# A change to a kernel

A Trainium2 kernel in raw Bass. Each change is traced through the code before it is run; then its result is given, and at the end why.

## The inputs

From the reference program:

~~~python
kernel_name = 'mk_prb_d1_jaxref_r4_77c3dc'
_drawn_inputs = setup_inputs
def setup_inputs(seed: int=0):
    np.random.seed(seed)
    _w = jnp.asarray
    def _L0_attn_setup():
        import jax, jax.numpy as jnp
        import numpy as np
        B, S, DIN, DIM = (1, 1024, 256, 256)
        NH, NKV = (16, 4)
        HD = DIM // NH
        GS = NH // NKV
        key = jax.random.key(seed)
        ks = jax.random.split(key, 5)
        def w(k, shape, fan_in):
            return jax.random.normal(k, shape, jnp.float32) * fan_in ** (-0.5)
        return {'x': jax.random.normal(ks[0], (B, S, DIN), jnp.float32), 'wq': w(ks[1], (DIM, DIN), DIN), 'wk': w(ks[2], (NKV * HD, DIN), DIN), 'wv': w(ks[3], (NKV * HD, DIN), DIN), 'wo': w(ks[4], (DIM, DIM), DIM)}
    _L0_attn_in = _L0_attn_setup()
    def _L0_ffn_setup():
        import jax, jax.numpy as jnp
        import numpy as np
        B, N, D = (4, 1024, 256)
        E, S, F = (16, 64, 512)
        DO = 256
        EPS = 1e-05
        def _layernorm(x, g, b):
            mu = jnp.mean(x, axis=-1, keepdims=True)
            var = jnp.mean(jnp.square(x - mu), axis=-1, keepdims=True)
            return (x - mu) * jax.lax.rsqrt(var + EPS) * g + b
        key = jax.random.key(seed)
        ks = jax.random.split(key, 8)
        d = {'x': jax.random.normal(ks[0], (B, N, D), dtype=jnp.float32), 'norm_g': jnp.ones((D,), jnp.float32), 'norm_b': jnp.zeros((D,), jnp.float32), 'slot_g': jnp.ones((D,), jnp.float32), 'slot_b': jnp.zeros((D,), jnp.float32), 'scale': jnp.ones((1,), jnp.float32), 'slot_embeds': jax.random.normal(ks[1], (E, S, D), jnp.float32) / np.sqrt(D), 'Wg': jax.random.normal(ks[2], (E, D, F), jnp.float32) * np.sqrt(2.0 / (D + F)), 'bg': jnp.zeros((E, F), jnp.float32), 'Wu': jax.random.normal(ks[3], (E, D, F), jnp.float32) * np.sqrt(2.0 / (D + F)), 'bu': jnp.zeros((E, F), jnp.float32), 'Wd': jax.random.normal(ks[4], (E, F, DO), jnp.float32) * np.sqrt(2.0 / (F + DO)), 'bd': jnp.zeros((E, DO), jnp.float32)}
        return d
    _L0_ffn_in = _L0_ffn_setup()
    _d = {'L0_attn_x': _L0_attn_in['x'], 'L0_attn_wq': _L0_attn_in['wq'], 'L0_attn_wk': _L0_attn_in['wk'], 'L0_attn_wv': _L0_attn_in['wv'], 'L0_attn_wo': _L0_attn_in['wo'], 'L0_ffn_norm_g': _L0_ffn_in['norm_g'], 'L0_ffn_norm_b': _L0_ffn_in['norm_b'], 'L0_ffn_slot_g': _L0_ffn_in['slot_g'], 'L0_ffn_slot_b': _L0_ffn_in['slot_b'], 'L0_ffn_scale': _L0_ffn_in['scale'], 'L0_ffn_slot_embeds': _L0_ffn_in['slot_embeds'], 'L0_ffn_Wg': _L0_ffn_in['Wg'], 'L0_ffn_bg': _L0_ffn_in['bg'], 'L0_ffn_Wu': _L0_ffn_in['Wu'], 'L0_ffn_bu': _L0_ffn_in['bu'], 'L0_ffn_Wd': _L0_ffn_in['Wd'], 'L0_ffn_bd': _L0_ffn_in['bd']}
    _x0 = _d['L0_attn_x']
    _d['L0_attn_x'] = jax.random.normal(jax.random.fold_in(jax.random.key(seed), 1), (4, 2048, 256), dtype=_x0.dtype)
    del _x0
    return _d
def setup_inputs(seed=0):
    import zlib
    import numpy as np
    out = dict(_drawn_inputs(seed))
    spreads = {'L0_ffn_norm_g': (1.0, 0.2),
     'L0_ffn_norm_b': (0.0, 0.1),
     'L0_ffn_slot_g': (1.0, 0.2),
     'L0_ffn_slot_b': (0.0, 0.1),
     'L0_ffn_bg': (0.0, 0.1),
     'L0_ffn_bu': (0.0, 0.1),
     'L0_ffn_bd': (0.0, 0.1)}
    factors = {}
    for name, (base, spread) in spreads.items():
        noise = np.random.default_rng([zlib.crc32(name.encode()), seed]).standard_normal(out[name].shape)
        drawn = base * np.exp(spread * noise) if base else spread * noise
        out[name] = jnp.asarray(drawn.astype(out[name].dtype))
    for name, factor in factors.items():
        out[name] = (out[name] * factor).astype(out[name].dtype)
    return out
~~~

## The kernel

This version passes the check below. Parts that the changes do not touch are left out, as marked.

~~~python
from contextlib import ExitStack
import concourse.bass as bass
from concourse import mybir
ALU = mybir.AluOpType
ACT = mybir.ActivationFunctionType
AX = mybir.AxisListType
F32 = mybir.dt.float32
BF16 = mybir.dt.bfloat16
F32R = mybir.dt.float32r
RMAX = bass.bass_isa.ReduceOp.max
P = 128
B, S, D = 4, 2048, 256
NH, NKV, HD = 16, 4, 16
GS = NH // NKV
E, SL, F = 16, 64, 512
NS = E * SL
DK = D // P
# ... lines 18 to 20 left out
CH = 512
# ... lines 22 to 24 left out
TPB = S // P
SB = NS // P
Q_PART = (0, 0, 1)
K_PART = (0, 1, 0)
KR = HD * len(Q_PART)
RG = 64
# ... lines 31 to 36 stand in the diff
    def sb(self, name, shape, dt=F32):
        return self.ctx.enter_context(self.nc.sbuf_tensor(f"{self.tag}_{name}", shape, dt))
    def ps(self, name, shape, dt=F32):
        return self.ctx.enter_context(self.nc.psum_tensor(f"{self.tag}_{name}", shape, dt))
    def sem(self, name):
        return self.ctx.enter_context(self.nc.semaphore(f"{self.tag}_{name}"))
def wait_apart(eng, sem, value, passed):
    eng.wait_ge(sem, value)
    eng.sem_inc(passed, 1)
def prepare(nc, w, io):
    with ExitStack() as ctx:
# ... lines 48 to 54 left out
        st, mv, rs = a.sb("st", [P, SB, 6]), a.sb("mv", [P, SB, 2]), a.sb("rs", [P, SB])
        bank = a.ps("bank", [P, 8, 512])
        loaded, zeroed, made = a.sem("loaded"), a.sem("zeroed"), a.sem("made")
        rooted, high = a.sem("rooted"), a.sem("high")
        step, scaled, turned, kept = a.sem("step"), a.sem("scaled"), a.sem("turned"), a.sem("kept")
        ident = w["ident"]
        NLOAD = 13
        jobs = []
        jobs.append(([(wq[:, m, k * P:(k + 1) * P], P, (k * DK + m) * P) for k in range(DK) for m in range(DK)],
                     w["wqT"][:, :, :].rearrange("p k n -> p (k n)"), P))
# ... lines 65 to 71 stand in the diff
                     w["buT"][:, :, :].rearrange("p f e -> p (f e)"), P))
        jobs.append(([(gb[:, :], 2 * DK, 0)], w["gbT"][:, :], P))
        for k in range(DK):
            for h in range(SB // 4):
                jobs.append(([(se[:, 4 * h + j, k * P:(k + 1) * P], P, j * P) for j in range(4)],
                             w["seTh"][:, k, h * 512:(h + 1) * 512], P))
        with nc.Block() as block:
            @block.sync
            def _(sp):
                pm = lambda t: t.rearrange("(m p) d -> p m d", p=P)
                sp.dma_start(wq[:], pm(io["wq"])).then_inc(loaded, 16)
                sp.dma_start(wkv[0:64, :], io["wv"]).then_inc(loaded, 16)
                sp.dma_start(wkv[64:128, :], io["wk"]).then_inc(loaded, 16)
                sp.dma_start(wo[:], pm(io["wo"])).then_inc(loaded, 16)
                sp.dma_start(se[:], pm(io["slot_embeds"].rearrange("e s d -> (e s) d"))).then_inc(loaded, 16)
                sp.dma_start(bgr[:], io["bg"]).then_inc(loaded, 16)
                sp.dma_start(bur[:], io["bu"]).then_inc(loaded, 16)
                for t, v in ((sg, "slot_g"), (sbb, "slot_b")):
                    for h in range(2):
                        sp.dma_start(t[:, h * P:(h + 1) * P],
                                     io[v][h * P:(h + 1) * P].partition_broadcast(P)).then_inc(loaded, 16)
# ... lines 93 to 114 left out
            def _(dve):
# ... lines 116 to 140 left out
                for i, (parts, dest, _) in enumerate(jobs):
                    dve.wait_ge(turned, i + 1)
                    src = bank[:, i % 8, 0:dest.shape[1]]
                    if i == 0:
                        for k in range(DK):
                            for r in range(NRG):
                                ins = nc.vector.tensor_copy(
                                    w["wqT"][:, k, :].rearrange("p (g d r e) -> p r g e d", g=NKV, d=HD, r=NRG)[:, r],
# ... lines 149 to 160 stand in the diff
            def _(pe):
                pe.wait_ge(made, 2)
                pe.wait_ge(loaded, 16 * (NLOAD + 1))
                for i, (parts, dest, _) in enumerate(jobs):
                    if i == 6:
                        pe.wait_ge(scaled, SB)
                    if i >= 8:
                        pe.wait_ge(kept, i - 7)
                    for src, rows, col in parts:
                        last = nc.tensor.transpose(bank[:, i % 8, col:col + rows], src, ident[0:rows, 0:rows])
                    last.then_inc(turned, 1)
def project(nc, w, io, scr):
    with ExitStack() as ctx:
# ... lines 174 to 188 left out
        sem = a.sem
        x_in = [sem(f"x_in{q}") for q in range(2)]
# ... lines 191 to 384 left out
def attend(nc, w, scr):
# ... lines 386 to 449 left out
    before = {e: fills[n - NBANK] for n, e in enumerate(fills) if n >= NBANK}
    turn = {e: n for n, e in enumerate(e for e in fills if e[0] != "s")}
    with ExitStack() as ctx:
# ... lines 453 to 468 left out
        sem = a.sem
# ... lines 470 to 488 left out
        with nc.Block() as block:
            @block.sync
            def _(sp):
                def load(b, g):
                    for j in range(len(Q_PART)):
                        for rg in range(NRG):
                            r = slice(RG * rg + HD * j, RG * rg + HD * (j + 1))
                            if b == 0 and HD * j >= 32:
                                sp.wait_ge(zeroed[g], 2 * NRG)
                            sp.dma_start(qs[r, g].bitcast(F32), scr["q_in"][b, Q_PART[j], g, rg]).then_inc(loaded[g], 16)
                            sp.dma_start(ks[r, g].bitcast(F32), scr["k_in"][b, K_PART[j], g]).then_inc(loaded[g], 16)
                    sp.dma_start(v[:, g].rearrange("p (c t) w -> p c (t w)", c=CPB),
                                 scr["v_in"][b, :, g]).then_inc(loaded[g], 16)
                def load_first(g):
                    load(0, g)
                    for rg in range(NRG):
                        for hl in range(2):
                            row = RG * rg + KR + hl
                            sp.dma_start(ks[row:row + 1, g, :].bitcast(F32),
                                         w["ones"][0:S // 64, :].bitcast(F32)).then_inc(ones_set[g], 16)
# ... lines 509 to 629 left out
            def _(pe):
                for s in ALL_STEPS:
                    for e in program(s):
# ... lines 633 to 645 left out
                        elif e[0] == "x":
# ... lines 647 to 654 left out
                            wd = CH if j < c else (t + 1) * P
                            nc.tensor.matmul(ring[:, bank_of[e], 0:wd], qs[r, g, c, q0:q0 + P],
                                             ks[r, g, j * CH:j * CH + wd], start=True, stop=True).then_inc(mb_ready, 1)
                        elif e[0] == "m":
# ... lines 659 to 661 left out
                            nc.tensor.transpose(ring[0:2 * ROWS, bank_of[e], 0:P],
                                                nml[:].rearrange("p r a x -> p (r a x)").bitcast(F32),
                                                w["ident"][:]).then_inc(mb_ready, 1)
                        elif e[0] == "c":
# ... lines 666 to 668 left out
                            for t in range(TPC):
                                last = nc.tensor.transpose(ring[:, bank_of[e], t * P:(t + 1) * P],
                                                           cT[:, c % 2, t * P:(t + 1) * P], w["ident"][:])
                            last.then_inc(mb_ready, 1)
                        else:
# ... lines 674 to 680 left out
                            for h in range(GS):
                                last = nc.tensor.matmul(acc[VW * h:VW * (h + 1), off:CH], v[:, bg % NKV, kb, :],
# ... lines 683 to 689 stand in the diff
    PHASES = [("L", 0), ("L", 1)]
    for b in range(B):
        PHASES += [("P", b, 0), ("P", b, 1)] + ([("L", b + 2)] if b + 2 < B else [])
    half_of = lambda ph: 2 * ph[1] + ph[2]
    early = lambda b: range(AHEAD) if b + 1 < B else range(0)
    with ExitStack() as ctx:
        a = Alloc(nc, ctx, "dis")
# ... lines 697 to 703 stand in the diff
        rz = a.sb("rz", [P, SB])
        sl = a.sb("sl", [P, HB, D])
        slT = a.sb("slT", [P, HB, DK, P])
        ps = a.ps("ps", [P, 2, 4, 512])
        sem = a.sem
# ... lines 709 to 712 left out
        s_out = sem("s_out")
        (ones_set, yT_high, yT_split, first_high, first_split, lp_ready, lg_ready, nr_ready, cm_done, ca_ready, e1_ready,
         sub_done, d_ready, d_free, rz_ready, sl_ready, slT_ready, slT_kept) = (
            sem(n) for n in ("ones_set", "yT_high", "yT_split", "first_high", "first_split", "lp_ready", "lg_ready",
# ... lines 717 to 719 left out
        with nc.Block() as block:
            @block.sync
            def _(sp):
# ... lines 723 to 736 left out
                def slots_out(ph):
                    _, b, hf = ph
                    for q in range(HB):
                        sp.wait_ge(slT_kept, DK * (half_of(ph) * HB + q + 1))
                        for k in range(DK):
                            sp.dma_start(scr["slot_out"][b, hf * HB + q, k],
                                         slT[:, q, k, :].rearrange("p (e j) -> p e j", e=2)).then_inc(s_out, 16)
# ... lines 744 to 747 left out
                for i, ph in enumerate(PHASES):
                    turned = PHASES[i - 1] if i and PHASES[i - 1][0] == "P" else None
                    if ph[0] == "L":
                        b = ph[1]
                        for t in range(TPB):
                            sp.wait_ge(e1_ready, b * TPB + t + 1)
                            sp.dma_start(scr["e1"][b, t], e1[:, t % 2]).then_inc(e_out[t % 2], 16)
                            if t % TPC == TPC - 1:
                                load_yT(b * CPB + t // TPC + RING)
                            if turned and t == 7:
                                slots_out(turned)
                        sp.dma_start(scr["zr"][b], zr[:, b % 2, :]).then_inc(z_out[b % 2], 16)
                    else:
                        for c in range(CPB):
# ... lines 762 to 768 stand in the diff
                sp.wait_ge(s_out, 16 * DK * SB * B)
            @block.scalar
            def _(act):
# ... lines 772 to 778 stand in the diff
                    if b * TPB + t >= 2:
# ... lines 780 to 786 stand in the diff
                    if x:
                        act.wait_ge(s_out, 16 * DK * HB * x)
                    for q in range(HB):
                        act.wait_ge(slT_ready, x * HB + q + 1)
                        for k in range(DK):
                            nc.scalar.activation(slT[:, q, k, :], ps[:, i % 2, q, k * P:(k + 1) * P], ACT.Identity,
                                                 scale=w["gbT"][:, k:k + 1],
                                                 bias=w["gbT"][:, DK + k:DK + k + 1]).then_inc(slT_kept, 1)
                for i, ph in enumerate(PHASES):
                    turned = PHASES[i - 1] if i and PHASES[i - 1][0] == "P" else None
                    if ph[0] == "L":
                        b = ph[1]
                        if b >= 2:
# ... lines 800 to 806 stand in the diff
                            if b >= 1 and t >= TPB - AHEAD:
                                exp_tile(b - 1, t - (TPB - AHEAD))
                            if turned and t == 5:
                                keep_slots(i - 1, turned)
                        token_exp(b, TPB - 1)
                    else:
                        _, b, hf = ph
                        for t in range(TPB):
                            if hf or t not in early(b):
                                exp_tile(b, hf * TPB + t)
# ... lines 817 to 822 stand in the diff
                    hf, t = divmod(n, TPB)
# ... lines 824 to 830 stand in the diff
                    dve.wait_ge(d_free, TPB * (x + 1))
                    for q in range(HB):
                        s = ph[2] * HB + q
                        nc.vector.reciprocal(rz[:, s:s + 1], ps[:, i % 2, q, D:D + 1]).then_inc(rz_ready, 1)
                    for q in range(HB):
                        s = ph[2] * HB + q
                        dve.wait_ge(rz_ready, x * HB + q + 1)
                        if x:
                            dve.wait_ge(slT_ready, (x - 1) * HB + q + 1)
# ... lines 840 to 843 left out
                nc.vector.tensor_copy(yTh[:, 0], yTl[:, 0].bitcast(F32)).then_inc(first_high, 1)
                dve.wait_ge(first_high, 1)
                nc.vector.tensor_tensor(yTl[:, 0], yTl[:, 0].bitcast(F32), yTh[:, 0].bitcast(F32),
                                        ALU.subtract).then_inc(first_split, 1)
                for i, ph in enumerate(PHASES):
                    turned = PHASES[i - 1] if i and PHASES[i - 1][0] == "P" else None
                    if ph[0] == "L":
                        b = ph[1]
                        if turned:
                            slots(i - 1, turned)
                        for t in range(TPB):
                            n = b * TPB + t
# ... lines 856 to 870 stand in the diff
                    else:
                        _, b, hf = ph
                        for t in range(TPB):
                            if hf or t not in early(b):
                                less_max(b, hf * TPB + t)
                            if turned and t == 7:
                                slots(i - 1, turned)
                slots(len(PHASES) - 1, PHASES[-1])
            @block.gpsimd
            def _(pool):
                def split(n):
                    if 1 <= n < B * CPB:
# ... lines 883 to 886 left out
                        nc.gpsimd.tensor_tensor(yTl[:, q], yTl[:, q].bitcast(F32), yTh[:, q].bitcast(F32),
                                                ALU.subtract).then_inc(yT_split, 1)
                def column_maxes(b):
                    wait_apart(pool, cm_done, TPB * (b + 1), passed)
# ... lines 891 to 902 left out
            def _(pe):
# ... lines 904 to 918 left out
                for i, ph in enumerate(PHASES):
                    turned = PHASES[i - 1] if i and PHASES[i - 1][0] == "P" else None
                    released(i)
                    if ph[0] == "L":
                        b = ph[1]
                        for t in range(TPB):
                            n = b * CPB + t // TPC
                            if t % TPC == 0:
                                if n:
                                    pe.wait_ge(yT_split, n)
                                else:
                                    pe.wait_ge(first_split, 1)
                            if t >= 2:
                                pe.wait_ge(lg_ready, b * TPB + t - 1)
                            for h in range(2):
                                for k in range(DK):
                                    for lhs, rhs in ((yTh, "seTh"), (yTh, "seTl"), (yTl, "seTh")):
                                        last = nc.tensor.matmul(ps[:, i % 2, 2 * (t % 2) + h, :],
# ... lines 937 to 940 left out
                            last.then_inc(lp_ready, 1)
                            if turned and t == 3:
                                turn(i - 1, turned)
                    else:
                        _, b, hf = ph
                        for t in range(TPB):
                            if turned and t == 6:
                                turn(i - 1, turned)
                            m = half_of(ph) * CPB + t // TPC
                            if t % TPC == 0:
                                pe.wait_ge(y_in[m % 2], 16 * (m // 2 + 1))
# ... lines 952 to 973 stand in the diff
        gp = a.ps("gp", [P, FB, B * SL])
# ... lines 975 to 981 stand in the diff
            sem(n) for n in ("gu_ready", "gate_ready", "h_ready", "o_ready", "eo_ready"))
# ... lines 983 to 1015 stand in the diff
            def _(act):
                for e in range(E):
                    for f in range(FB):
                        act.wait_ge(gu_ready, 2 * e + f // 2 + 1)
                        if e >= 2:
                            act.wait_ge(h_ready, FB * (e - 2) + f + 1)
                        nc.scalar.activation(gate[:, e % 2, f, :], gp[:, f, :], ACT.Gelu,
                                             bias=w["bgT"][:, f, e:e + 1]).then_inc(gate_ready, 1)
            @block.vector
            def _(dve):
                def hidden(e):
                    if e >= 2:
                        dve.wait_ge(o_ready, e - 1)
                    for f in range(FB):
                        dve.wait_ge(gate_ready, FB * e + f + 1)
                        nc.vector.scalar_tensor_tensor(out=h[:, e % 2, f, :], in0=up[:, f, :],
                                                       scalar=w["buT"][:, f, e:e + 1], in1=gate[:, e % 2, f, :],
# ... lines 1033 to 1039 stand in the diff
                        nc.vector.tensor_tensor(eo[:, e % 2, r, :], op[:, e % 2, r, :], bd[:, e % NB, :],
                                                ALU.add).then_inc(eo_ready, 1)
                hidden(0)
                for e in range(1, E):
                    hidden(e)
                    output(e - 1)
                output(E - 1)
            @block.tensor
# ... lines 1048 to 1088 stand in the diff
        part = a.sb("part", [P, 2, D])
        o = a.sb("o", [P, 2, D])
# ... lines 1091 to 1121 stand in the diff
            @block.scalar
            def _(act):
                def store(b, t):
# ... lines 1125 to 1133 stand in the diff
                        n = b * TPB + t
                        act.wait_ge(turned, n + 1 + NB)
                        act.wait_ge(m_ready, n + 1)
                        nc.scalar.copy(e1h[:, q].rearrange("p s n -> p (s n)"),
# ... lines 1138 to 1140 left out
                    for t in (TPB - 2, TPB - 1):
                        store(b, t)
                for q in range(2):
# ... lines 1144 to 1149 stand in the diff
                        if t < TPB:
                            q = t % 2
                            dve.wait_ge(turned, n + 1 + NB)
# ... lines 1153 to 1156 left out
                            nc.vector.tensor_tensor(cl[:, q].rearrange("p k n -> p (k n)"), tp[:, q, 2, 0:D],
                                                    ch[:, q].rearrange("p k n -> p (k n)").bitcast(F32),
                                                    ALU.subtract).then_inc(cl_kept, 1)
                            dve.wait_ge(e1h_kept, n + 1)
                            nc.vector.tensor_tensor(e1l[:, q].rearrange("p s n -> p (s n)"),
                                                    tp[:, q, 0:2, :].rearrange("p a n -> p (a n)"),
                                                    e1h[:, q].rearrange("p s n -> p (s n)").bitcast(F32),
                                                    ALU.subtract).then_inc(e1l_kept, 1)
                        if t == 0:
                            dve.wait_ge(z_in, 16 * b + 16)
                            nc.vector.reciprocal(rz[:], zr[:]).then_inc(rz_ready, 1)
                            dve.wait_ge(rz_ready, b + 2)
                        if t > 0:
# ... lines 1170 to 1172 left out
                            dve.wait_ge(x_in[u % NB], 16 * (b * (TPB // NB) + u // NB) + 16)
                            nc.vector.scalar_tensor_tensor(out=part[:, q, :], in0=mp[:, q, 0:D],
                                                           scalar=rz[:, u:u + 1], in1=x[:, u % NB, :], op0=ALU.mult,
                                                           op1=ALU.add).then_inc(part_ready, 1)
                            dve.wait_ge(part_ready, n + 1)
                            dve.wait_ge(out[q], 16 * (b * H2 + u // 2) + 16)
                            nc.vector.tensor_tensor(o[:, q, :], part[:, q, :], mp[:, q, D:2 * D],
# ... lines 1180 to 1197 stand in the diff
                            q = t % 2
                            n = b * TPB + t
                            pe.wait_ge(in_[t % NB], 32 * (b * (TPB // NB) + t // NB) + 32)
                            pe.wait_ge(e1l_kept, n + 1)
                            pe.wait_ge(cl_kept, n + 1)
                            for s in range(SB):
                                nc.tensor.transpose(tp[:, q, s // 4, (s % 4) * P:(s % 4 + 1) * P],
                                                    e1[:, t % NB, s * P:(s + 1) * P], w["ident"][:])
                            for k in range(DK):
                                last = nc.tensor.transpose(tp[:, q, 2, k * P:(k + 1) * P], c[:, t % NB, k * P:(k + 1) * P],
                                                           w["ident"][:])
                            last.then_inc(turned, 1)
                        if t > 0:
# ... lines 1211 to 1216 stand in the diff
                            for k in range(DK):
                                for lhs, rhs in ((ch, woh), (ch, wol), (cl, woh)):
                                    nc.tensor.matmul(mp[:, q, D:2 * D], lhs[:, q, k, :], rhs[:, k, :],
                                                     start=(k == 0 and rhs is woh and lhs is ch),
                                                     stop=(k == DK - 1 and lhs is cl))
                            pe.wait_ge(e1l_kept, n + 3)
                            for s in range(SB):
                                for lhs, rhs in ((e1h, eoh), (e1h, eol), (e1l, eoh)):
                                    last = nc.tensor.matmul(mp[:, q, 0:D], lhs[:, q, s, :], rhs[:, b, s, :],
                                                            start=(s == 0 and rhs is eoh and lhs is e1h),
                                                            stop=(s == SB - 1 and lhs is e1l))
                            last.then_inc(m_ready, 1)
def block_kernel(nc, x, wq, wk, wv, wo, norm_g, norm_b, slot_g, slot_b, scale, slot_embeds,
# ... lines 1230 to 1242 left out
    io = {
        "x": x.rearrange("b (c t p) d -> (b c) p t d", p=P, t=TPC),
        "x_tile": x.rearrange("b (n p) d -> b n p d", p=P),
# ... lines 1246 to 1251 left out
    scr = {
# ... lines 1253 to 1261 left out
        "ctx_in": c_d.rearrange("b (n p) d -> b n p d", p=P),
        "e1": e_d, "zr": z_d,
        "slot_out": s_d.rearrange("(s e) p k (b j) -> b s k p e j", e=2, b=B),
        "slot_in": s_d,
        "eo_out": o_d.rearrange("b (e j) d -> e b j d", e=E),
        "eo_in": o_d.rearrange("b (s p) d -> b p s d", p=P),
    }
# ... lines 1269 to 1275 stand in the diff
        }
        with ExitStack() as early:
            b = Alloc(nc, early, "w")
            w["causal"] = b.sb("causal", [P, CH])
            w["wqT"], w["wkvT"] = b.sb("wqT", [P, DK, D]), b.sb("wkvT", [P, DK, P])
# ... lines 1281 to 1289 stand in the diff
_OUTS = [((B, S, D), 'float32')]
def kernel(**inputs):
# ... lines 1292 to 1308 left out
~~~

## The check

Each version is built for the chip and then run in the instruction-level simulator with its race detector on. The run must end, and the outputs must be finite and agree with the reference within bounds. A version can fail by a data race, a semaphore race, a deadlock, NaN or inf, wrong values, a read of memory that it has not written, or a refusal by the build. The simulator fills memory that was never written with NaN and refuses most reads of bytes that still belong to an earlier tile.

## Change 1, to the kernel above

~~~diff
--- before.py
+++ after.py
@@ -31,6 +31,7 @@
 NRG = P // RG
 HL = GS // NRG
 VW = 32
+NPRE = 4
 class Alloc:
     def __init__(self, nc, ctx, tag):
         self.nc, self.ctx, self.tag = nc, ctx, tag
@@ -65,7 +66,7 @@
         jobs.append(([(wkv[:, k * P:(k + 1) * P], P, k * P) for k in range(DK)],
                      w["wkvT"][:, :, :].rearrange("p k n -> p (k n)"), P))
         jobs.append(([(wo[:, m, k * P:(k + 1) * P], P, (k * DK + m) * P) for k in range(DK) for m in range(DK)],
-                     w["woT"][:, :, :].rearrange("p k n -> p (k n)"), P))
+                     w["woh"][:, :, :].rearrange("p k n -> p (k n)"), P))
         jobs.append(([(bgr[:, f * P:(f + 1) * P], E, f * E) for f in range(F // P)],
                      w["bgT"][:, :, :].rearrange("p f e -> p (f e)"), P))
         jobs.append(([(bur[:, f * P:(f + 1) * P], E, f * E) for f in range(F // P)],
@@ -149,12 +150,13 @@
                                     bank[:, 0, k * D:(k + 1) * D].rearrange("p (g e r d) -> p r g e d", g=NKV, r=NRG,
                                                                             d=HD)[:, r])
                         ins.then_inc(kept, 1)
-                    elif i >= 6:
+                    elif i == 2 or i >= 6:
                         nc.vector.tensor_copy(dest, src).then_inc(high, 1)
-                        dve.wait_ge(high, i - 5)
+                        dve.wait_ge(high, max(1, i - 4))
                         k, h = divmod(i - 6, 2)
-                        nc.vector.tensor_tensor(w["seTl"][:, k, h * 512:(h + 1) * 512], src, dest.bitcast(F32),
-                                                ALU.subtract).then_inc(kept, 1)
+                        low = (w["wol"][:, :, :].rearrange("p k n -> p (k n)") if i == 2 else
+                               w["seTl"][:, k, h * 512:(h + 1) * 512])
+                        nc.vector.tensor_tensor(low, src, dest.bitcast(F32), ALU.subtract).then_inc(kept, 1)
                     else:
                         nc.vector.tensor_copy(dest, src).then_inc(kept, 1)
             @block.tensor
@@ -683,7 +685,7 @@
                                                         pr[:, n % NPR, h, off:CH], start=(n % NU in first),
                                                         stop=(n % NU in final), skip_group_check=True)
                             last.then_inc(pv_done, 1)
-def dispatch(nc, w, scr):
+def dispatch(nc, w, io, scr, pre):
     HB = SB // 2
     RING = 3
     AHEAD = 6
@@ -697,7 +699,7 @@
         passed = a.sem("passed")
         yTh, yTl = a.sb("yTh", [P, RING, DK, CH], F32R), a.sb("yTl", [P, RING, DK, CH], F32R)
         y = a.sb("y", [P, 2, TPC, D + 2])
-        lg = a.sb("lg", [P, 2, TPB, NS])
+        lgs = [pre["lg"], a.sb("lg", [P, TPB, NS])]
         e1 = a.sb("e1", [P, 2, NS])
         nr, zr = a.sb("nr", [P, 2, TPB]), a.sb("zr", [P, 2, TPB])
         cm = a.sb("cm", [P, 2, NS])
@@ -762,7 +764,16 @@
                             load_y(half_of(ph) * CPB + c + 2)
                             if turned and c == 1:
                                 slots_out(turned)
-                slots_out(PHASES[-1])
+                    if ph == ("P", B - 2, 1):
+                        sp.wait_ge(d_free, 2 * TPB * (B - 1))
+                        for e in range(NPRE):
+                            for dst, src in zip(pre["weights"](e), (io["Wg"][e], io["Wu"][e], io["Wd"][e])):
+                                sp.dma_start(dst, src).then_inc(pre["in"][e], 16)
+                sp.wait_ge(s_out, 16 * DK * HB * (2 * B - 1))
+                for q in range(HB):
+                    sp.wait_ge(slT_kept, DK * (HB * (2 * B - 1) + q) + 1)
+                    sp.dma_start(scr["slot_out"][B - 1, HB + q, 0],
+                                 slT[:, q, 0, :].rearrange("p (e j) -> p e j", e=2)).then_inc(s_out, 16)
                 for q in range(2):
                     sp.wait_ge(e_out[q], 16 * B * TPB // 2)
                     sp.wait_ge(z_out[q], 16 * B // 2)
@@ -772,7 +783,7 @@
                 def exp_tile(b, n):
                     hf, t = divmod(n, TPB)
                     act.wait_ge(sub_done, 2 * TPB * b + n + 1)
-                    cols = lg[:, b % 2, t, hf * 512:(hf + 1) * 512]
+                    cols = lgs[b % 2][:, t, hf * 512:(hf + 1) * 512]
                     nc.scalar.activation(cols, cols, ACT.Exp).then_inc(d_ready, 1)
                 def token_exp(b, t):
                     act.wait_ge(nr_ready, b * TPB + t + 1)
@@ -780,7 +791,7 @@
                         act.wait_ge(e_out[t % 2], 16 * ((b * TPB + t) // 2))
                     if t == 0 and b >= 2:
                         act.wait_ge(z_out[b % 2], 16 * (b // 2))
-                    nc.scalar.activation(e1[:, t % 2], lg[:, b % 2, t, :], ACT.Exp, bias=nr[:, b % 2, t:t + 1],
+                    nc.scalar.activation(e1[:, t % 2], lgs[b % 2][:, t, :], ACT.Exp, bias=nr[:, b % 2, t:t + 1],
                                          accum_out=zr[:, b % 2, t:t + 1]).then_inc(e1_ready, 1)
                 def keep_slots(i, ph):
                     x = half_of(ph)
@@ -800,7 +811,7 @@
                             act.wait_ge(d_free, 2 * TPB * (b - 1))
                         for t in range(TPB):
                             act.wait_ge(lp_ready, b * TPB + t + 1)
-                            nc.scalar.copy(lg[:, b % 2, t, :], ps[:, i % 2, 2 * (t % 2):2 * (t % 2) + 2, :]
+                            nc.scalar.copy(lgs[b % 2][:, t, :], ps[:, i % 2, 2 * (t % 2):2 * (t % 2) + 2, :]
                                            .rearrange("p a n -> p (a n)")).then_inc(lg_ready, 1)
                             if t > 0:
                                 token_exp(b, t - 1)
@@ -817,6 +828,10 @@
                             if turned and t == 9:
                                 keep_slots(i - 1, turned)
                 keep_slots(len(PHASES) - 1, PHASES[-1])
+                for q in range(HB):
+                    act.wait_ge(slT_kept, DK * (HB * (2 * B - 1) + q) + 2)
+                    act.dma_start(scr["slot_out"][B - 1, HB + q, 1],
+                                  slT[:, q, 1, :].rearrange("p (e j) -> p e j", e=2)).then_inc(s_out, 16)
             @block.vector
             def _(dve):
                 def less_max(b, n):
@@ -824,7 +839,7 @@
                     h = slice(hf * 512, (hf + 1) * 512)
                     dve.wait_ge(ca_ready, 2 * b + hf + 1)
                     dve.wait_ge(e1_ready, b * TPB + t + 1)
-                    nc.vector.tensor_tensor(lg[:, b % 2, t, h], lg[:, b % 2, t, h], cm[:, b % 2, h],
+                    nc.vector.tensor_tensor(lgs[b % 2][:, t, h], lgs[b % 2][:, t, h], cm[:, b % 2, h],
                                             ALU.subtract).then_inc(sub_done, 1)
                 def slots(i, ph):
                     x = half_of(ph)
@@ -856,15 +871,15 @@
                             dve.wait_ge(lg_ready, n + 1)
                             if b >= 2 and t == 0:
                                 dve.wait_ge(e1_ready, (b - 1) * TPB)
-                            nc.vector.tensor_reduce(nr[:, b % 2, t:t + 1], lg[:, b % 2, t, :], AX.X, ALU.max,
+                            nc.vector.tensor_reduce(nr[:, b % 2, t:t + 1], lgs[b % 2][:, t, :], AX.X, ALU.max,
                                                     negate=True).then_inc(nr_ready, 1)
                             if t == 0:
                                 if b >= 2:
                                     dve.wait_ge(sub_done, 2 * TPB * (b - 1))
-                                nc.vector.tensor_copy(cm[:, b % 2], lg[:, b % 2, t, :]).then_inc(cm_done, 1)
+                                nc.vector.tensor_copy(cm[:, b % 2], lgs[b % 2][:, t, :]).then_inc(cm_done, 1)
                             else:
                                 dve.wait_ge(cm_done, n)
-                                nc.vector.tensor_tensor(cm[:, b % 2], cm[:, b % 2], lg[:, b % 2, t, :],
+                                nc.vector.tensor_tensor(cm[:, b % 2], cm[:, b % 2], lgs[b % 2][:, t, :],
                                                         ALU.max).then_inc(cm_done, 1)
                             if b >= 1 and t >= TPB - AHEAD:
                                 less_max(b - 1, t - (TPB - AHEAD))
@@ -952,22 +967,22 @@
                             pe.wait_ge(d_ready, half_of(ph) * TPB + t + 1)
                             for q in range(HB):
                                 last = nc.tensor.matmul(ps[:, i % 2, q, 0:D + 1],
-                                                        lg[:, b % 2, t, (hf * HB + q) * P:(hf * HB + q + 1) * P],
+                                                        lgs[b % 2][:, t, (hf * HB + q) * P:(hf * HB + q + 1) * P],
                                                         y[:, m % 2, t % TPC, 0:D + 1], start=(t == 0),
                                                         stop=(t == TPB - 1))
                             last.then_inc(d_free, 1)
                 turn(len(PHASES) - 1, PHASES[-1])
-def experts(nc, w, io, scr):
+def experts(nc, w, io, scr, pre, com):
     FB = F // P
     RB = B * SL // P
     NB = 4
-    NGU, NDN = 3, 2
     with ExitStack() as ctx:
         a = Alloc(nc, ctx, "exp")
         wg, wu = a.sb("wg", [P, NB, DK, F]), a.sb("wu", [P, NB, DK, F])
         wd = a.sb("wd", [P, NB, FB, D])
         sl = a.sb("sl", [P, NB, DK, B * SL])
         bd = a.sb("bd", [P, NB, D])
+        weights = lambda e: pre["weights"](e) if e < NPRE else (wg[:, e % NB], wu[:, e % NB], wd[:, e % NB])
         gate = a.sb("gate", [P, 2, FB, B * SL])
         h = a.sb("h", [P, 2, FB, B * SL])
         eo = a.sb("eo", [P, 2, RB, D])
@@ -975,7 +990,9 @@
         up = a.ps("up", [P, FB, B * SL])
         op = a.ps("op", [P, 2, RB, D])
         sem = a.sem
+        sl_in = [sem(f"sl_in{q}") for q in range(NB)]
         gu_in = [sem(f"gu_in{q}") for q in range(NB)]
+        bd_in = [sem(f"bd_in{q}") for q in range(NB)]
         down_in = [sem(f"down_in{q}") for q in range(NB)]
         out = [sem(f"out{q}") for q in range(2)]
         gu_ready, gate_ready, h_ready, o_ready, eo_ready = (
@@ -983,33 +1000,49 @@
         with nc.Block() as block:
             @block.sync
             def _(sp):
-                def load_gu(e):
-                    q = e % NB
+                def load_slots(e):
                     if e >= NB:
                         sp.wait_ge(gu_ready, 2 * (e - NB) + 2)
-                    for dst, src in ((sl[:, q], scr["slot_in"][e]), (wg[:, q], io["Wg"][e]), (wu[:, q], io["Wu"][e])):
-                        sp.dma_start(dst, src).then_inc(gu_in[q], 16)
+                    sp.dma_start(sl[:, e % NB], scr["slot_in"][e]).then_inc(sl_in[e % NB], 16)
+                def load_gu(e):
+                    if NPRE <= e < E:
+                        if e >= NPRE + NB:
+                            sp.wait_ge(gu_ready, 2 * (e - NB) + 2)
+                        for dst, src in ((wg[:, e % NB], io["Wg"][e]), (wu[:, e % NB], io["Wu"][e])):
+                            sp.dma_start(dst, src).then_inc(gu_in[e % NB], 16)
                 def load_down(e):
-                    q = e % NB
+                    if NPRE <= e < E:
+                        if e >= NPRE + NB:
+                            sp.wait_ge(o_ready, e - NB + 1)
+                        sp.dma_start(wd[:, e % NB], io["Wd"][e]).then_inc(down_in[e % NB], 16)
+                def load_bias(e):
                     if e >= NB:
-                        sp.wait_ge(o_ready, e - NB + 1)
                         sp.wait_ge(eo_ready, RB * (e - NB + 1))
-                    for dst, src in ((wd[:, q], io["Wd"][e]), (bd[:, q], io["bd"][e].partition_broadcast(P))):
-                        sp.dma_start(dst, src).then_inc(down_in[q], 16)
+                    sp.dma_start(bd[:, e % NB], io["bd"][e].partition_broadcast(P)).then_inc(bd_in[e % NB], 16)
                 def store(e):
                     sp.wait_ge(eo_ready, RB * (e + 1))
                     for b in range(B):
                         r = slice(SL * (b % 2), SL * (b % 2) + SL)
                         sp.dma_start(scr["eo_out"][e, b], eo[r, e % 2, b // 2, :]).then_inc(out[e % 2], 16)
                 for e in range(NB):
+                    load_slots(e)
+                for e in range(NB):
+                    load_bias(e)
+                for e in range(NPRE, NPRE + NB):
                     load_gu(e)
                     load_down(e)
                 for e in range(E):
                     if e + NB < E:
+                        load_slots(e + NB)
+                    if e >= NPRE:
                         load_gu(e + NB)
                     store(e)
                     if e + NB < E:
+                        load_bias(e + NB)
+                    if e >= NPRE:
                         load_down(e + NB)
+                    if e == E - NB:
+                        com["load_first"](sp)
                 for q in range(2):
                     sp.wait_ge(out[q], 16 * B * (E // 2))
             @block.scalar
@@ -1033,7 +1066,7 @@
                                                        op0=ALU.add, op1=ALU.mult).then_inc(h_ready, 1)
                 def output(e):
                     dve.wait_ge(o_ready, e + 1)
-                    dve.wait_ge(down_in[e % NB], 16 * NDN * (e // NB + 1))
+                    dve.wait_ge(bd_in[e % NB], 16 * (e // NB + 1))
                     if e >= 2:
                         dve.wait_ge(out[e % 2], 16 * B * (e // 2))
                     for r in range(RB):
@@ -1048,41 +1081,56 @@
             def _(pe):
                 def gate_up(e):
                     q = e % NB
-                    pe.wait_ge(gu_in[q], 16 * NGU * (e // NB + 1))
+                    pe.wait_ge(sl_in[q], 16 * (e // NB + 1))
+                    if e < NPRE:
+                        pe.wait_ge(pre["in"][e], 16 * 3)
+                    else:
+                        pe.wait_ge(gu_in[q], 16 * 2 * ((e - NPRE) // NB + 1))
                     for half in range(FB // 2):
                         if e >= 1:
                             pe.wait_ge(h_ready, FB * (e - 1) + 2 * half + 2)
                         for f in (2 * half, 2 * half + 1):
-                            for dst, wt in ((gp, wg), (up, wu)):
+                            for dst, wt in zip((gp, up), weights(e)):
                                 for k in range(DK):
-                                    last = nc.tensor.matmul(dst[:, f, :], wt[:, q, k, f * P:(f + 1) * P], sl[:, q, k, :],
+                                    last = nc.tensor.matmul(dst[:, f, :], wt[:, k, f * P:(f + 1) * P], sl[:, q, k, :],
                                                             start=(k == 0), stop=(k == DK - 1))
                         last.then_inc(gu_ready, 1)
                 def down(e):
-                    pe.wait_ge(down_in[e % NB], 16 * NDN * (e // NB + 1))
+                    if e >= NPRE:
+                        pe.wait_ge(down_in[e % NB], 16 * ((e - NPRE) // NB + 1))
                     pe.wait_ge(h_ready, FB * e + FB)
                     if e >= 2:
                         pe.wait_ge(eo_ready, RB * (e - 1))
                     for r in range(RB):
                         for f in range(FB):
                             last = nc.tensor.matmul(op[:, e % 2, r, :], h[:, e % 2, f, r * P:(r + 1) * P],
-                                                    wd[:, e % NB, f, :], start=(f == 0), stop=(f == FB - 1))
+                                                    weights(e)[2][:, f, :], start=(f == 0), stop=(f == FB - 1))
                     last.then_inc(o_ready, 1)
                 gate_up(0)
                 for e in range(1, E):
                     gate_up(e)
                     down(e - 1)
                 down(E - 1)
-def combine(nc, w, io, scr):
+def combine_inputs(ctx, nc, io, scr, pre):
+    NB = 4
+    a = Alloc(nc, ctx, "com")
+    com = {"e1": pre["e1"], "eo": pre["eo"], "c": a.sb("c", [P, NB, D]), "x": a.sb("x", [P, NB, D]),
+           "in": [a.sem(f"in{q}") for q in range(NB)], "x_in": [a.sem(f"x_in{q}") for q in range(NB)]}
+    def load_first(sp):
+        for t in range(NB):
+            sp.dma_start(com["e1"][:, t], scr["e1"][0, t]).then_inc(com["in"][t], 16)
+            sp.dma_start(com["c"][:, t], scr["ctx_in"][0, t]).then_inc(com["in"][t], 16)
+            sp.dma_start(com["x"][:, t], io["x_tile"][0, t]).then_inc(com["x_in"][t], 16)
+    com["load_first"] = load_first
+    return com
+def combine(nc, w, io, scr, com):
     NB = 4
     with ExitStack() as ctx:
         a = Alloc(nc, ctx, "com")
-        eo = a.sb("eo", [P, B, SB, D])
+        eo = com["eo"]
         eoh, eol = a.sb("eoh", [P, B, SB, D], F32R), a.sb("eol", [P, B, SB, D], F32R)
-        woh, wol = a.sb("woh", [P, DK, D], F32R), a.sb("wol", [P, DK, D], F32R)
-        e1 = a.sb("e1", [P, NB, NS])
-        c = a.sb("c", [P, NB, D])
-        x = a.sb("x", [P, NB, D])
+        woh, wol = w["woh"], w["wol"]
+        e1, c, x = com["e1"], com["c"], com["x"]
         e1h, e1l = a.sb("e1h", [P, 2, SB, P], F32R), a.sb("e1l", [P, 2, SB, P], F32R)
         ch, cl = a.sb("ch", [P, 2, DK, P], F32R), a.sb("cl", [P, 2, DK, P], F32R)
         zr, rz = a.sb("zr", [P, TPB]), a.sb("rz", [P, TPB])
@@ -1091,31 +1139,34 @@
         tp = a.ps("tp", [P, 2, 3, 512])
         mp = a.ps("mp", [P, 2, 512])
         sem = a.sem
-        in_ = [sem(f"in{q}") for q in range(NB)]
-        x_in = [sem(f"x_in{q}") for q in range(NB)]
+        in_, x_in = com["in"], com["x_in"]
         out = [sem(f"out{q}") for q in range(2)]
         (z_in, turned, e1h_kept, e1l_kept, ch_kept, cl_kept, m_ready, rz_ready, part_ready, o_ready,
-         wo_high, wo_split, eo_high, eo_split) = (
+         eo_high, eo_split, first_high, first_split) = (
             sem(n) for n in ("z_in", "turned", "e1h_kept", "e1l_kept", "ch_kept", "cl_kept", "m_ready", "rz_ready",
-                             "part_ready", "o_ready", "wo_high", "wo_split", "eo_high", "eo_split"))
+                             "part_ready", "o_ready", "eo_high", "eo_split", "first_high", "first_split"))
         eo_in = [sem(f"eo_in{b}") for b in range(B)]
         credits = [(turned, NB), (e1l_kept, 2), (cl_kept, 2), (m_ready, 2), (o_ready, NB), (rz_ready, 1),
-                   (out[0], 16), (out[1], 16)]
+                   (out[0], 16), (out[1], 16), (eo_split, 1)]
         H2 = TPB // 2
         with nc.Block() as block:
             @block.sync
             def _(sp):
                 for s, n in credits:
                     sp.sem_inc(s, n)
-                with sp.Fori(0, B) as b:
+                def load(b, n, t):
+                    q = t % NB
+                    sp.wait_ge(turned, n + 1)
+                    sp.dma_start(e1[:, q], scr["e1"][b, t]).then_inc(in_[q], 16)
+                    sp.dma_start(c[:, q], scr["ctx_in"][b, t]).then_inc(in_[q], 16)
+                    sp.wait_ge(o_ready, n + 1)
+                    sp.dma_start(x[:, q], io["x_tile"][b, t]).then_inc(x_in[q], 16)
+                sp.dma_start(zr[:], scr["zr"][0]).then_inc(z_in, 16)
+                for t in range(NB, TPB):
+                    load(0, t, t)
+                with sp.Fori(1, B) as b:
                     for t in range(TPB):
-                        q = t % NB
-                        n = b * TPB + t
-                        sp.wait_ge(turned, n + 1)
-                        sp.dma_start(e1[:, q], scr["e1"][b, t]).then_inc(in_[q], 16)
-                        sp.dma_start(c[:, q], scr["ctx_in"][b, t]).then_inc(in_[q], 16)
-                        sp.wait_ge(o_ready, n + 1)
-                        sp.dma_start(x[:, q], io["x_tile"][b, t]).then_inc(x_in[q], 16)
+                        load(b, b * TPB + t, t)
                         if t == 0:
                             sp.wait_ge(rz_ready, b + 1)
                             sp.dma_start(zr[:], scr["zr"][b]).then_inc(z_in, 16)
@@ -1125,9 +1176,10 @@
                     act.wait_ge(o_ready, b * TPB + t + 1 + NB)
                     act.dma_start(io["out_tile"][b, t], o[:, t % 2]).then_inc(out[t % 2], 16)
                 act.dma_start(eo[:, 0], scr["eo_in"][0]).then_inc(eo_in[0], 16)
-                act.wait_ge(turned, NB + 1)
                 for b in range(1, B):
                     act.dma_start(eo[:, b], scr["eo_in"][b]).then_inc(eo_in[b], 16)
+                act.wait_ge(eo_in[0], 16)
+                nc.scalar.copy(eoh[:, 0], eo[:, 0]).then_inc(first_high, 1)
                 with act.Fori(0, B) as b:
                     for t in range(TPB):
                         q = t % 2
@@ -1144,6 +1196,8 @@
                     act.wait_ge(out[q], 16 * (B * H2 + 1))
             @block.vector
             def _(dve):
+                dve.wait_ge(first_high, 1)
+                nc.vector.tensor_tensor(eol[:, 0], eo[:, 0], eoh[:, 0].bitcast(F32), ALU.subtract).then_inc(first_split, 1)
                 with dve.Fori(0, B) as b:
                     for t in range(TPB + 1):
                         n = b * TPB + t
@@ -1180,18 +1234,14 @@
                                                     ALU.add).then_inc(o_ready, 1)
             @block.gpsimd
             def _(pool):
-                nc.gpsimd.tensor_copy(woh[:], w["woT"][:]).then_inc(wo_high, 1)
-                pool.wait_ge(wo_high, 1)
-                nc.gpsimd.tensor_tensor(wol[:], w["woT"][:], woh[:].bitcast(F32), ALU.subtract).then_inc(wo_split, 1)
-                for b in range(B):
+                for b in range(1, B):
                     pool.wait_ge(eo_in[b], 16)
                     nc.gpsimd.tensor_copy(eoh[:, b], eo[:, b]).then_inc(eo_high, 1)
-                    pool.wait_ge(eo_high, b + 1)
+                    pool.wait_ge(eo_high, b)
                     nc.gpsimd.tensor_tensor(eol[:, b], eo[:, b], eoh[:, b].bitcast(F32),
                                             ALU.subtract).then_inc(eo_split, 1)
             @block.tensor
             def _(pe):
-                pe.wait_ge(wo_split, 1)
                 with pe.Fori(0, B) as b:
                     for t in range(TPB + 1):
                         if t < TPB:
@@ -1211,6 +1261,7 @@
                             u, q = t - 1, (t - 1) % 2
                             n = b * TPB + u
                             if u == 0:
+                                pe.wait_ge(first_split, 1)
                                 pe.wait_ge(eo_split, b + 1)
                             pe.wait_ge(o_ready, n - 1 + NB)
                             pe.wait_ge(cl_kept, n + 3)
@@ -1269,7 +1320,7 @@
     with ExitStack() as ctx:
         a = Alloc(nc, ctx, "w")
         w = {
-            "ident": a.sb("ident", [P, P]), "woT": a.sb("woT", [P, DK, D]),
+            "ident": a.sb("ident", [P, P]), "woh": a.sb("woh", [P, DK, D], F32R), "wol": a.sb("wol", [P, DK, D], F32R),
             "seTh": a.sb("seTh", [P, DK, NS], F32R), "seTl": a.sb("seTl", [P, DK, NS], F32R),
             "bgT": a.sb("bgT", [P, F // P, E]), "buT": a.sb("buT", [P, F // P, E]),
             "ones": a.sb("ones", [P, NKV * S // P], F32R), "power": a.sb("power", [P, SB]), "gbT": a.sb("gbT", [P, 2 * DK]),
@@ -1281,9 +1332,22 @@
             prepare(nc, w, io)
             project(nc, w, io, scr)
             attend(nc, w, scr)
-        dispatch(nc, w, scr)
-        experts(nc, w, io, scr)
-        combine(nc, w, io, scr)
+        with ExitStack() as late:
+            b = Alloc(nc, late, "pre")
+            lg = b.sb("lg", [P, TPB, NS])
+            flat = lg[:].rearrange("p t n -> p (t n)")
+            size = DK * F
+            def weights(e):
+                wg, wu, wd = (flat[:, (3 * e + i) * size:(3 * e + i + 1) * size] for i in range(3))
+                return (wg.rearrange("p (k f) -> p k f", f=F), wu.rearrange("p (k f) -> p k f", f=F),
+                        wd.rearrange("p (k o) -> p k o", o=D))
+            pre = {"lg": lg, "weights": weights, "in": [b.sem(f"in{e}") for e in range(NPRE)],
+                   "e1": flat[:, 3 * NPRE * size:].rearrange("p (q n) -> p q n", n=NS),
+                   "eo": flat[:, 0:B * SB * D].rearrange("p (b s d) -> p b s d", b=B, s=SB)}
+            dispatch(nc, w, io, scr, pre)
+            com = combine_inputs(late, nc, io, scr, pre)
+            experts(nc, w, io, scr, pre, com)
+            combine(nc, w, io, scr, com)
 _INS = ['L0_attn_x', 'L0_attn_wq', 'L0_attn_wk', 'L0_attn_wv', 'L0_attn_wo', 'L0_ffn_norm_g', 'L0_ffn_norm_b',
         'L0_ffn_slot_g', 'L0_ffn_slot_b', 'L0_ffn_scale', 'L0_ffn_slot_embeds', 'L0_ffn_Wg', 'L0_ffn_bg',
         'L0_ffn_Wu', 'L0_ffn_bu', 'L0_ffn_Wd', 'L0_ffn_bd']
~~~

### Trace

1. Inventory, in diff order.
- `NPRE = 4` is new.
- prepare: job 2 writes `w["woh"]`, and a second pass writes `w["wol"]`. `high` now counts job 2.
- dispatch: `lgs = [pre["lg"], a.sb("lg", ...)]`. Weight DMAs for experts 0 to 3 go into `pre["lg"]` and raise `pre["in"]`. The last slot stores are split between sp and act on `s_out`.
- experts: `sl_in`, `gu_in`, `bd_in`, `down_in` replace two groups. `weights(e)` picks the buffers. `com["load_first"]` is issued at e = 12.
- combine: `e1`, `eo`, `c`, `x`, `in`, `x_in` come from outside. zr batch 0 is loaded before the loop. `act.wait_ge(turned, NB + 1)` is gone. Batch 0 of eo is split by act and dve with `first_high` and `first_split`. `(eo_split, 1)` joins `credits`. Pool splits b = 1 to 3.
- block_kernel: `woT` becomes `woh`/`wol`, and `late` holds `pre` and `com`.

2. Do the `high` counts in prepare fit? Job 2 increments to 1 and waits max(1, -2) = 1. Job 6 makes 2 and waits 2. Job 9 makes 5 and waits 5. `kept` still rises once per job, so `pe.wait_ge(kept, i - 7)` is unaffected. The source `bank[:, 2, 0:512]` holds four 128-column transposes. Jobs 8 and 9 reuse banks 0 and 1 only. `divmod(-4, 2)` feeds nothing, since the conditional takes `wol`. Both results are F32R tiles written by VectorE, with a wait between write and read.

3. Space in dispatch, in bytes. Persistent: 512 + 4096 + 16384 + 512 + 256 + 32 + 16 = 21808. `pre["lg"]`: 16·1024·4 = 65536. Dispatch: 24576 + 8256 + 65536 + 8192 + 256 + 8192 + 32 + 4096 + 4096 = 123232. The sum is 210576. The Trainium skill's SBUF page gives about 208 KiB usable, so about 2,200 remain. Experts need 95536 + 81920 = 177456, and combine about 185776. Both fit.

4. Do the `flat` views overlap in a harmful way? Weights take 12 · 1024 = 12288 elements. `e1` takes 12288 to 16384, exactly 4·1024. `eo` takes 0 to 8192, over expert weights, but is written only in combine's block, after PE's reads in the experts block. `load_first` at e = 12 writes only `e1`, `c` and `x`, none of which experts uses.

5. Are weights loaded over live logits? The phases end L3, P20, P21, P30, P31. After P21, sp waits `d_free` 2·16·3 = 96, which is six P phases of 16. Batch 2 is the last in `lgs[0]`; batch 3 uses `lgs[1]`. DVE and ACT accesses precede PE through `cm_done`/`ca_ready`, `e1_ready`, `sub_done` and `d_ready`. That `d_free` wait closes it. The DMAs may outlive the block, but their destination and semaphores live in `late`, and PE waits 48 = 3·16 on each.

6. Last slot stores. Seven phases give `s_out` 7·8·16 = 896, which sp waits for. For q = 0, sp waits `slT_kept` 57 (k = 0 done) and act 58 (k = 1 done). For q = 3 these are 63 and 64. The final wait is 1024 = 896 + 8·16. Act's stores follow its own wait at 896 in `keep_slots`, so no late increment can stand in for an earlier one. The final value needs every increment.

7. Experts. Prelude: slots 0 to 3, biases 0 to 3, weights 4 to 7. PE at e = 4 waits `gu_in[0]` 32, at e = 8 64, at e = 12 96. Load 8 waits `gu_ready` 10, the end of `gate_up(4)`. Load 8 of `wd` waits `o_ready` 5, the end of `down(4)`. At sp's e = 12 the guard `NPRE <= e < E` makes loads of 16 empty. `sl_in` and `bd_in` reach 16·(e // 4 + 1), and each refill waits on its reader. `down(0)` has no DMA wait of its own, but `gate_up(0)` on PE already waited for all three weights. No cycle appears.

8. Combine, tile loads. `in_[0]` holds 32 from `load_first`, which is what PE waits for at b = 0, t = 0. `load(0, 4, 4)` waits `turned` 5 = 4 credits + tile 0, and then raises slot 0 to 64. At b = 1, t = 0, sp waits `rz_ready` 2 and loads zr for batch 1. At b = 3 it waits for 4. These counts are right.

9. Who can meet the waits on `eo_split`? Sp adds one through `(eo_split, 1)`, last in `credits`. Pool adds one for each of b = 1, 2, 3. PE waits `eo_split` ≥ b + 1 at u = 0: 1, 2, 3, 4. For b = 0 a value of 1 is made either by sp's credit or by pool's split of batch 1. Is pool's increment ordered after sp's? Pool waits `eo_in[1]`, raised by an act DMA. Act issues it with nothing before it: the removed `act.wait_ge(turned, NB + 1)` was what tied it to sp and PE. Thus no chain runs from sp's credit to pool's increment.

10. Could PE already know of sp's credit? Before that wait PE has passed `in_[0]`, `in_[1]` (filled in experts), `e1l_kept` ≥ 2 and `cl_kept` ≥ 2, both satisfiable by credits standing earlier in the list, then `first_split`. That one comes from dve, after act's copy, after `eo_in[0]`; sp is in none of it. Dve's `z_in` wait follows its first split increments, and PE's waits do not require it. So the two candidates stay unordered.

11. Are the older credits alike? `turned` is raised by PE only after its `e1l_kept` credit wait, later in sp's order. `o_ready` is raised by dve after its `out` credit wait. `rz_ready` rises after `z_in`, whose DMA follows all credits. `m_ready` follows PE's `o_ready` wait. Each of these increments is ordered behind its credit; `eo_split` is the only one that is not.

12. Does it harm data? Batch 0 is guarded by `first_split`. By b = 1, PE has consumed in_ loads that sp issued after its credits, so ≥ 2 does imply pool's first split. Values stay right, and this is purely a semaphore ambiguity.

13. Weighing. Space, aliasing, counts and progress hold. The one fault is the first `eo_split` wait, which increments from two unordered engines can meet. It is present on every schedule as a missing order, though a checker that accepts whichever increment came first would let it through. The forecast is a semaphore race in combine, with moderate confidence.

Verdict before the run: it fails with a semaphore race (chance of passing: 36 in 100).

### Result

The version failed with a semaphore race.

~~~text
SemaphoreRace: Pool (I-37050) increments semaphore 243:com_eo_split from 1 to 2 and is not ordered after PE (I-37109)'s wait for it >= 1, which can be met by SP (I-36185) (incremented it to 1) and also by this update: on hardware the wait may pass after either.
~~~

## Trying a fix

Steps 9 and 10 found this fault: PE (I-37109) waits for `com_eo_split` >= 1, SP (I-36185) supplies the credit, and Pool (I-37050) raises 1 to 2 unordered. Pool must wait for the credit before its first split; this keeps every count and the early eo loads.

~~~diff
--- before.py
+++ after.py
@@ -1235,4 +1235,5 @@
             @block.gpsimd
             def _(pool):
+                pool.wait_ge(eo_split, 1)
                 for b in range(1, B):
                     pool.wait_ge(eo_in[b], 16)
~~~

Only sp's credit can meet Pool's new wait, because all of Pool's increments of `eo_split` follow it. They are therefore ordered after the increment that PE's first wait counts, and 2, 3 and 4 then mean the splits of batches 1, 2 and 3. Sp adds its credits without waiting, so no deadlock can form, and no space changes. The remaining risk is a second fault in combine that the early stop hid. Chance of passing: 86 in 100.

The patched version passed the check.

The pass confirms that Pool's wait for SP's credit closes the race and that nothing else in combine fails the check; the patched version was not run on a chip. Pool's copy of batch 1 into `eoh` also waits for the credit, although only its increment of `eo_split` needed that order.

## Why change 1 failed

The rule that decides the case is settled: an increment that a wait for at least a count did not count is safe when it is ordered after the wait, or after the increments that the wait counted, and races only when it is ordered after neither. Pool's first increment was ordered after neither. Before the change Pool alone raised `eo_split`, once per batch and in its own order, so no credit could stand in for a split.

By the code a chip would not be harmed, though this was not run. At b = 0 PE also waits `first_split`. Before its wait for 2, PE has consumed tile loads that SP issues after the credits, so 2 implies Pool's batch 1 split; 3 and 4 follow likewise.

The trace in hindsight. The forecast was right, by the right cause, and the patched version's pass bears it out. One phrase is false. Step 9: "Act issues it with nothing before it"; `act.dma_start(eo[:, 0], ...)` stands before it, but no wait does, so the finding holds. These counts recompute: 210576 bytes in dispatch, `d_free` 96, `s_out` 896 and 1024, `gu_in[0]` 32, 64, 96. The failing run settles the doubt in step 13 whether the checker would accept whichever increment came first. Step 12's finding that the data stays right agrees with the code.

To carry over. When a credit increment from one engine is added to a semaphore that another engine raises, check that the second engine's first increment is ordered after the credit or after the wait. A separate wait that protects the data does not by itself remove the ambiguity.
